# A change to a kernel

A Trainium2 kernel in Tile. Each change is traced through the code before it is run; then its result is given, and at the end why.

## The inputs

From the reference program:

~~~python
kernel_name = 'mk_conv_preact_d2_conv_nchw256_23fb9d'
~~~

The reference program's inputs, by name, type and shape:

~~~text
x: float32 [16, 256, 64, 64]
L0_conv_base_kernel: float32 [8, 32, 32, 3, 3]
L0_conv_ap_w1: float32 [64, 256]
L0_conv_ap_b1: float32 [64]
L0_conv_ap_w2: float32 [8, 64]
L0_conv_ap_b2: float32 [8]
L0_conv_meta_w1: float32 [64, 256]
L0_conv_meta_b1: float32 [64]
L0_conv_meta_w2: float32 [256, 64]
L0_conv_meta_b2: float32 [256]
L1_conv_Wq: float32 [256, 256]
L1_conv_bq: float32 [256]
L1_conv_Wkv: float32 [512, 256]
L1_conv_bkv: float32 [512]
L1_conv_Wproj: float32 [256, 256]
L1_conv_bproj: float32 [256]
L1_conv_dwc_w: float32 [32, 1, 5, 5]
L1_conv_dwc_b: float32 [32]
L1_conv_scale_param: float32 [1, 1, 256]
~~~

## The kernel

This version passes the check below. Parts that the changes do not touch are left out, as marked.

~~~python
import math
from contextlib import ExitStack
import concourse.bass as bass
import concourse.tile as tile
from concourse import mybir
from concourse.bass import ts
from concourse._compat import with_exitstack
F32 = mybir.dt.float32
AF = mybir.ActivationFunctionType
ALU = mybir.AluOpType
AX = mybir.AxisListType
PSUM = bass.MemoryType.PSUM
P = 128
C = 256
H = W = 64
N = H * W
HID = 64
NH, HD = 8, 32
CH = 512
NCH = N // CH
# ... lines 21 to 29 stand in the diff
KR, KC = BR + 4, BC + 4
KS = KC + 1
KP = KR * KS - 1
NV = 6
EPS_GN = 1e-5
EPS = 1e-6
KB = HD * 9
KW = 2 * KB + 2 * P
K_ID, K_G8, K_GM, K_CG, K_SG, K_SEL, K_END = 0, 128, 256, 260, 278, 296, 424
@with_exitstack
def conv_attention(ctx: ExitStack, tc: tile.TileContext, x, consts, kw, b1, w2, b2, b2r,
                   wkv, wq, brow, srow, wp, bp, dwb, band, out):
    nc = tc.nc
    B = x.shape[0]
# ... lines 44 to 50 stand in the diff
    op = pool("outs", 2)
    sp = pool("stats", 2)
    rotp = pool("rot", 1)
    wtp = pool("wt", 1)
    dcp = pool("scratch1", 1, space=bass.MemoryType.DRAM)
    ps = pool("ps", 5, space=PSUM)
    psk = pool("psk", 1, space=PSUM)
    pss = pool("pss", 1, space=PSUM)
    def const(name, shape, src=None):
        t = cp.tile(shape, F32, tag=name, name=name)
        if src is not None:
            nc.sync.dma_start(t, src)
        return t
    def bank(name):
        return ps.tile([P, CH], F32, tag="bank", name=name)
    def halves(a):
        return a.rearrange("(t p) n -> p t n", p=P)
# ... lines 68 to 87 stand in the diff
    gmask = ct[:, K_GM:K_GM + 4]
    cgrid = ct[:, K_CG:K_CG + 18]
    sgrid = ct[:, K_SG:K_SG + 18]
    sel = ct[:, K_SEL:K_SEL + P]
    b1_t = const("b1", [HID, 2], b1)
    w2_t = const("w2", [HID, 2 * C], w2)
    b2_t = const("b2", [P, 2], b2)
    b2r_t = const("b2r", [P, 2, HD], b2r)
    mhalf = const("mhalf", [P, 2])
    nc.gpsimd.memset(mhalf, -0.5)
    phalf = const("phalf", [P, 2])
# ... lines 99 to 105 stand in the diff
        nc.gpsimd.memset(v[:, :, HD, :], 1.0)
        vbuf.append(v)
    def gn_coefs(st, b, which):
# ... lines 109 to 149 stand in the diff
        pmod = pa[:, 2:].rearrange("p (t o) -> p t o", t=2)
        for t in range(2):
            for j in range(4):
# ... lines 153 to 159 stand in the diff
        nc.vector.tensor_add(mod, pmod, b2r_t)
# ... lines 161 to 183 stand in the diff
            hat = rotp.tile([P, 3, 18], F32, tag="hat", name=f"hat_{b}_{t}")
            nc.vector.tensor_scalar(hat[:, 0, :], u, -1.0, 0.0, ALU.mult, ALU.max)
# ... lines 186 to 191 stand in the diff
            nc.vector.tensor_scalar(hat[:, :, 9:18], hat[:, :, 9:18], a[:, t:t + 1], None, ALU.mult)
            nc.vector.tensor_mul(
                mix.rearrange("p n (y x) -> p n y x", y=3),
                hy.unsqueeze(3).to_broadcast([P, 9, 3, 3]),
                hx.unsqueeze(2).to_broadcast([P, 9, 3, 3]),
# ... lines 197 to 239 stand in the diff
                nc.sync.dma_start(d[:, :, W:CROWS], src[:, :, 0:hi])
            elif hi > N:
                nc.gpsimd.tensor_copy(d[:, :, CROWS - W:CROWS], mean)
# ... lines 243 to 254 stand in the diff
                r, dx = divmod(k, 3)
                to, of = max(0, 1 - dx), max(0, dx - 1)
                n = W - abs(dx - 1)
                for j in range(4):
                    for q in range(4):
                        nc.tensor.matmul(
                            pcs[q].rearrange("p (r w) -> p r w", w=W)[ts(j, HD), :, to:to + n],
                            lhsT=wt[ts(q, HD), j, k, :],
                            rhs=g[ts(q, HD), j, r:r + ROWS, of:of + n],
# ... lines 264 to 284 stand in the diff
    band_t = const("band", [KP, HD, BR * BC], band)
    eps_t = const("eps", [P, C])
    wscr = dcp.tile([P, 2, 3 * C], F32, tag="wraw", name="wraw")
    bscr = dcp.tile([1, 3 * C], F32, tag="braw", name="braw")
    wl = {}
    for name, src, bsrc in (("kv", wkv, brow[C:3 * C]), ("q", wq, brow[0:C])):
# ... lines 291 to 297 stand in the diff
        wsp.tile([P, C], F32, tag=k, name=f"soft{n}") for n, k in enumerate(("wkv", "wq", "bkv", "bq"))
    )
    sw = rp.tile([P, C], F32, tag="r1", name="soft4")
    nc.sync.dma_start(inv_t, srow.partition_broadcast(P))
    nc.scalar.activation(sa, inv_t, AF.Abs)
    nc.scalar.activation(se, sa, AF.Exp, scale=-1.0)
    nc.vector.tensor_scalar(su, se, 1.0, None, ALU.add)
    nc.scalar.activation(sa, su, AF.Ln)
    nc.vector.tensor_scalar(su, su, -1.0, None, ALU.add)
    nc.vector.tensor_scalar(sw, su, 1e-30, None, ALU.max)
    nc.vector.reciprocal(sw, sw)
    nc.vector.tensor_mul(sa, sa, sw)
    nc.vector.tensor_scalar(su, su, 0.0, None, ALU.is_equal)
    nc.vector.tensor_add(sa, sa, su)
    nc.vector.tensor_mul(sa, sa, se)
    nc.vector.tensor_scalar(inv_t, inv_t, 0.0, None, ALU.max)
    nc.vector.tensor_add(inv_t, inv_t, sa)
    nc.vector.reciprocal(inv_t, inv_t)
    nc.vector.tensor_scalar(eps_t, inv_t, EPS, None, ALU.mult)
    for (w, br), lo in zip(wl.values(), (0, 2 * C)):
        for t in range(2):
            nc.vector.tensor_mul(w[:, t, 0:C], w[:, t, 0:C], inv_t)
        nc.vector.tensor_mul(br[:, 0:C], br[:, 0:C], inv_t[0:1])
        n = w.shape[2]
        nc.sync.dma_start(wscr[:, :, lo:lo + n], w)
        nc.sync.dma_start(bscr[:, lo:lo + n], br)
    pb = pss.tile([P, 2], F32, tag="small", name="pb")
    for co in range(2):
        for t in range(2):
            nc.tensor.matmul(pb[:, co:co + 1], lhsT=wp_t[:, t, ts(co, P)], rhs=dwb_t[:, t:t + 1],
                             start=t == 0, stop=t == 1)
    nc.vector.tensor_add(bp_t, bp_t, pb)
    vpad = [dcp.tile([BC, H + 4, NJ, C], F32, tag=f"vpad{n}", name=f"vpad{n}") for n in range(2)]
    zt = xp.tile([BC * NJ, 2, C], F32, tag="x", name="zero")
    nc.gpsimd.memset(zt, 0.0)
    for v in vpad:
        for k in range(BC):
            for y in (0, H + 2):
# ... lines 336 to 399 stand in the diff
                nc.tensor.matmul(
                    pkv[hh],
                    lhsT=r[:, j, ts(hh, P)],
                    rhs=vbuf[n % NV][:, j, :, 4 * hh:4 * hh + 4],
                    start=T == 0, stop=T == NT - 1,
                )
        if n == NT // 2 - 1:
            kvx = sp.tile([P, 2, HD + 1, 4], F32, tag="kvx", name=f"kvx_{b}", bufs=1)
            for hh in range(2):
                nc.vector.tensor_mul(kvx[:, hh], pkv[hh], gmask.unsqueeze(1).to_broadcast([P, HD + 1, 4]))
            state[b]["kvx"] = kvx
    def load_blocks(b, n):
        quarter, c = divmod(n, KC)
        k, J = (c - 2) % BC, (c - 2) // BC
        lo, hi = max(0, -J), min(NJ, NJ - J)
        R = NR // 4 * quarter
        v = vpad[b % 2]
        at = ((k * (H + 4) + BR * R) * NJ + lo + J) * C
        nc.sync.dma_start(
            vh[c:KP:KS, ts(quarter % 2, NR // 4), lo:hi, :].rearrange("p R J n -> p R (J n)"),
            bass.AP(v.tensor, v.offset + at, [[NJ * C, KR], [BR * NJ * C, NR // 4], [1, (hi - lo) * C]]),
        )
    def depthwise(b, half, c):
        if c == 0:
            state[b]["fm"] = fmp.tile([P, 16, C], F32, tag="fm", name=f"fm_{b}_{half}")
        fm = state[b]["fm"]
        vb = vh.rearrange("p R (m j) (c h) -> p R m j c h", j=4, h=NH)
        pd = bank(f"pd_{b}_{half}_{c}").rearrange("p (k n) -> p k n", k=4)
        for k in range(4):
            for j in range(4):
                nc.tensor.matmul(
                    pd[ts(j, HD), k, :].rearrange("p (R m h) -> p R m h", R=4, m=4),
                    lhsT=band_t[:, c + k, :],
                    rhs=vb[:, :, :, j, c + k, :],
                    start=True, stop=True,
                    tile_position=(0, HD * j),
# ... lines 436 to 500 stand in the diff
                    py[:, co].rearrange("p y (J c) -> p J y c", c=BC),
                    lhsT=wp_t[:, t, ts(co, P)],
# ... lines 503 to 591 stand in the diff
    from concourse.bass_utils import run_bass_kernel_spmd
    a = {k.replace("L0_conv_", "").replace("L1_conv_", ""): np.asarray(v) for k, v in inputs.items()}
    x = a["x"]
    B = x.shape[0]
    p = np.arange(P)
    grid = np.arange(3, dtype=np.float32) - 1
    yy, xx = (v.ravel() for v in np.meshgrid(grid, grid, indexing="ij"))
    consts = np.concatenate(
        [
            np.eye(P),
            (p[:, None] // 8 == p[None, :] // 8) / 8.0,
            p[:, None] // HD == np.arange(4)[None, :],
            np.tile(np.concatenate([xx, yy]), (P, 1)),
            np.tile(np.concatenate([yy, -xx]), (P, 1)),
# ... lines 606 to 609 left out
    def by_channel(v):
        return v.reshape(NH, HD, *v.shape[1:]).swapaxes(0, 1).reshape(v.shape)
    def by_half(v):
        return v.reshape(2, P, -1).swapaxes(0, 1).reshape(P, -1)
    def column(v):
        return v.reshape(2, P).T
    wkv, bkv = a["Wkv"], a["bkv"]
    band = np.zeros((KR, KS, HD, BR, BC), np.float32)
    for r in range(BR):
        for c in range(BC):
            band[r:r + 5, c:c + 5, :, r, c] = a["dwc_w"][:, 0].transpose(1, 2, 0)
    arrays = {
        "x": x.reshape(B, C, N),
        "consts": consts,
        "kw": np.concatenate([by_half(a["base_kernel"].transpose(0, 2, 1, 3, 4).reshape(C, KB)),
                              by_half(np.concatenate([a["ap_w1"], a["meta_w1"]]).T)], axis=1),
        "b1": np.stack([a["ap_b1"], a["meta_b1"]], axis=1),
        "w2": np.concatenate([np.repeat(a["ap_w2"].T, HD, axis=1), a["meta_w2"].T], axis=1),
        "b2": column(np.repeat(a["ap_b2"], HD)),
        "b2r": np.repeat(a["meta_b2"].reshape(2, 4, 1, HD), HD, axis=2).reshape(2, P, HD).swapaxes(0, 1),
        "wkv": np.concatenate([wkv[:C], by_channel(wkv[C:])]).T,
        "wq": a["Wq"].T,
        "brow": np.concatenate([a["bq"], bkv[:C], by_channel(bkv[C:])]),
        "srow": a["scale_param"].reshape(C),
        "wp": by_channel(a["Wproj"].T),
        "bp": column(a["bproj"]),
        "dwb": column(np.repeat(a["dwc_b"], NH)),
        "band": band.reshape(KR * KS, HD, BR * BC)[:KP],
# ... lines 638 to 640 left out
    args = [
        nc.dram_tensor(k, v.shape, mybir.dt.from_np(v.dtype), kind="ExternalInput").ap()
        for k, v in arrays.items()
    ]
    out = nc.dram_tensor("out", (B, C, N), F32, kind="ExternalOutput").ap()
# ... lines 646 to 648 left out
    return r.results[0]["out"].reshape(x.shape)
~~~

## The check

Each version is built for the chip and then run in the instruction-level simulator with its race detector on. The run must end, and the outputs must be finite and agree with the reference within bounds. A version can fail by a data race, a semaphore race, a deadlock, NaN or inf, wrong values, a read of memory that it has not written, or a refusal by the build. The simulator fills memory that was never written with NaN and refuses most reads of bytes that still belong to an earlier tile. Tile gives a tile its slot at its first write; tiles of one tag take their slots in the order in which the code first writes them, while other ready work may be reordered; a deadlock over slots is found when the kernel is built. The race detector takes semaphore waits and drains, with what follows from them, as order. Queue order serves between TensorE's matmuls and transposes, except in the row-tile case below; on another engine it does not order a compute instruction's write after an earlier compute instruction's read, whatever the distance. It also counts as data races, when nothing orders them, two engines on one PSUM bank and 32-partition quadrant, reads included; two matmuls from different row tiles of one tiling mode into one bank and quadrant; and two Pool instructions in which different Q7 cores both read or both write the same 16 partitions, the cores being counted from each operand's start partition. A wait on an engine's compute instruction covers its earlier compute instructions. Most reads of SBUF or PSUM bytes last written under another tensor's name are refused, padding included.

## Change 1, to the kernel above

~~~diff
--- before.py
+++ after.py
@@ -21,9 +21,8 @@
 NT = N // P
 ROWS = CH // W
 LATE, LEAD = 3, 3
-UNITS = {4: 1, 8: 2, 12: 3}
-STATS = 9
-NXB = 2
+UNITS, SECOND = {3: 1, 7: 2, 11: 3}, 9
+STATS = {3: (0, 1), 5: (2,), 7: (3, 4), 9: (5, 6), 11: (7,)}
 CROWS = CH + 2 * W
 BR, BC = 8, 4
 NR, NJ = H // BR, W // BC
@@ -44,7 +43,7 @@
     def pool(name, bufs, **kw):
         return ctx.enter_context(tc.tile_pool(name=name, bufs=bufs, **kw))
     cp = pool("const", 1)
-    xp = pool("xin", 11)
+    xp = pool("xin", 12)
     fmp = pool("fm", 1)
     wsp = pool("ws", 1)
     rp = pool("rows", 2)
@@ -68,20 +67,25 @@
     state = {}
     def load_stats(b, i):
         if i == 0:
-            state[b] = {"x": {}, "st": sp.tile([P, 2, NCH, 6], F32, tag="st0", name=f"st0_{b}", bufs=1)}
+            state[b] = {"x": {}, "k": {}, "xs": {},
+                        "st": sp.tile([P, 2, NCH, 6], F32, tag="st0", name=f"st0_{b}", bufs=1)}
             if b > 1:
-                state[b]["xs"] = wsp.tile([P, 2, CH], F32, tag="wkv", name=f"xs_{b}")
+                state[b]["xw"] = wsp.tile([P, 2, CH], F32, tag="wkv", name=f"xs_{b}")
         if b > 1:
-            xt = state[b]["xs"]
+            xt = state[b]["xw"]
             for t in range(2):
                 nc.sync.dma_start(xt[:, t, :], x[b, ts(t, P), ts(i, CH)])
         else:
             xt = xp.tile([P, 2, CH], F32, tag="x", name=f"xs_{b}_{i}")
             nc.sync.dma_start(xt, halves(x[b])[:, :, ts(i, CH)])
+        state[b]["xs"][i] = xt
+    def take_stats(b, i):
+        xt = state[b]["xs"].pop(i)
         for t in range(2):
             nc.vector.bn_stats(state[b]["st"][:, t, i, :], xt[:, t, :])
     for i in range(NCH):
         load_stats(0, i)
+        take_stats(0, i)
     ct = const("consts", [P, K_END], consts)
     ident = ct[:, K_ID:K_ID + P]
     g8 = ct[:, K_G8:K_G8 + P]
@@ -99,7 +103,11 @@
     nc.gpsimd.memset(phalf, 0.5)
     pi2 = const("pi2", [P, 1])
     nc.gpsimd.memset(pi2, math.pi / 2)
-    xbuf = [const(f"xr{n}", [P, 4, CROWS]) for n in range(NXB)]
+    xbuf = [const("xr", [P, 4, CROWS])]
+    xbuf.append(fmp.tile([P, 16, C], F32, tag="fm", name="xr_first").rearrange("p T n -> p (T n)")
+                [:, 0:4 * CROWS].rearrange("p (g n) -> p g n", g=4))
+    def rows_of(b, u):
+        return xbuf[u % 2 if b == 0 else 0]
     vbuf = []
     for n in range(NV):
         v = const(f"v{n}", [P, 2, HD + 1, NH])
@@ -109,41 +117,46 @@
         mv = sp.tile([P, 2, 2], F32, tag="mv", name=f"mv{which}_{b}")
         for t in range(2):
             nc.vector.bn_aggr(mv[:, t, :], st[:, t])
+        yield
         mean, var = mv[:, :, 0], mv[:, :, 1]
         co = sp.tile([P, 5, 2], F32, tag=f"co{which}", name=f"co{which}_{b}")
         a, pooled, d, v, m = (co[:, k, :] for k in range(5))
         pm = pss.tile([P, 2], F32, tag="small", name=f"pm{which}_{b}")
         nc.tensor.matmul(pm, lhsT=g8, rhs=mean, start=True, stop=True)
-        yield
         nc.vector.tensor_copy(m, pm)
         nc.vector.tensor_sub(d, mean, m)
         nc.vector.tensor_mul(v, d, d)
         nc.vector.tensor_add(v, v, var)
+        yield
         pv = pss.tile([P, 2], F32, tag="small", name=f"pv{which}_{b}")
         nc.tensor.matmul(pv, lhsT=g8, rhs=v, start=True, stop=True)
-        yield
         vs = sp.tile([P, 2], F32, tag="vs", name=f"vs{which}_{b}")
         nc.vector.tensor_scalar(vs, pv, EPS_GN, None, ALU.add)
         nc.gpsimd.tensor_tensor(a, vs, mhalf, ALU.pow)
+        yield
         if which == 0:
             nc.vector.tensor_mul(pooled, d, a)
         return a, pooled, m
     def load_kernels(b):
         state[b]["kw"] = xp.tile([P, KW], F32, tag="x", name=f"kw_{b}")
         nc.sync.dma_start(state[b]["kw"], kw)
-    def modulate(b):
+    def prepare(b):
+        a, pooled, mean = yield from gn_coefs(state[b]["st"], b, 0)
         kw_t = state[b]["kw"]
         w1_t = kw_t[:, 2 * KB:KW].rearrange("p (t n) -> p t n", t=2)
-        a, pooled, mean = yield from gn_coefs(state[b]["st"], b, 0)
+        gm = rotp.tile([P, 2, 4], F32, tag="gm", name=f"gm_{b}")
+        for t in range(2):
+            nc.vector.tensor_scalar(gm[:, t, :], gmask, mean[:, t:t + 1], None, ALU.mult)
+        yield
         ph = pss.tile([HID, 2], F32, tag="small", name=f"ph_{b}")
         for k in range(2):
             for t in range(2):
                 nc.tensor.matmul(ph[:, k:k + 1], lhsT=w1_t[:, t, ts(k, HID)], rhs=pooled[:, t:t + 1],
                                  start=t == 0, stop=t == 1)
-        yield
         h = sp.tile([HID, 2], F32, tag="h", name=f"h_{b}")
         nc.vector.tensor_add(h, ph, b1_t)
         nc.vector.tensor_scalar(h, h, 0.0, None, ALU.max)
+        yield
         pa = pss.tile([P, 2 + 2 * HD], F32, tag="small", name=f"pa_{b}")
         for k in range(2):
             nc.tensor.matmul(pa[:, k:k + 1], lhsT=w2_t[:, ts(k, P)], rhs=h[:, 0:1], start=True, stop=True)
@@ -153,7 +166,6 @@
                 nc.tensor.matmul(pmod[ts(j, HD), t, :], lhsT=h[:, 1:2].to_broadcast([HID, HD]),
                                  rhs=w2_t[:, C + HD * (4 * t + j):C + HD * (4 * t + j + 1)], start=True, stop=True,
                                  tile_position=(0, HD * j))
-        yield
         z = sp.tile([P, 2], F32, tag="z", name=f"z_{b}")
         nc.vector.tensor_add(z, pa[:, 0:2], b2_t)
         mod = rotp.tile([P, 2, HD], F32, tag="mod", name=f"mod_{b}")
@@ -161,23 +173,21 @@
         nc.scalar.activation(mod, mod, AF.Tanh, scale=0.5)
         cs = sp.tile([P, 3, 2], F32, tag="cs", name=f"cs_{b}")
         nc.scalar.activation(cs[:, 2, :], z, AF.Tanh)
-        nc.vector.tensor_scalar(mod, mod, 0.5, 0.5, ALU.mult, ALU.add)
         nc.scalar.activation(cs[:, 0, :], cs[:, 2, :], AF.Sin, bias=pi2, scale=math.pi / 4)
         nc.scalar.activation(cs[:, 1, :], cs[:, 2, :], AF.Sin, scale=math.pi / 4)
-        state[b]["gn0"] = (a, mean, cs, mod, kw_t)
-    def rotate(b):
-        a, mean, cs, mod, kw_t = state[b]["gn0"]
-        wt = wtp.tile([P, 4, 9, HD], F32, tag="wt", name=f"wt_{b}")
+        yield
         edge = wtp.tile([P, NH], F32, tag="edge", name=f"edge_{b}")
-        shift = wtp.tile([P, 2, 4], F32, tag="shift", name=f"shift_{b}")
-        gm = rotp.tile([P, 2, 4], F32, tag="gm", name=f"gm_{b}")
-        for t in range(2):
-            nc.vector.tensor_scalar(gm[:, t, :], gmask, mean[:, t:t + 1], None, ALU.mult)
         pe = pss.tile([P, NH], F32, tag="small", name=f"pedge_{b}")
         nc.tensor.matmul(pe, lhsT=sel, rhs=gm.rearrange("p t j -> p (t j)"), start=True, stop=True)
         nc.vector.tensor_copy(edge, pe)
         state[b]["edge"] = edge
-        for t in range(2):
+        nc.vector.tensor_scalar(mod, mod, 0.5, 0.5, ALU.mult, ALU.add)
+        yield
+        wt = wtp.tile([P, 4, 9, HD], F32, tag="wt", name=f"wt_{b}")
+        shift = wtp.tile([P, 2, 4], F32, tag="shift", name=f"shift_{b}")
+        state[b]["wt"], state[b]["shift"] = wt, shift
+        mixes, bases, rots, sums = [], [], [], []
+        def weights(t):
             u = rotp.tile([P, 18], F32, tag="u", name=f"u_{b}_{t}")
             nc.vector.tensor_scalar(u, cgrid, cs[:, 0, t:t + 1], None, ALU.mult)
             nc.vector.scalar_tensor_tensor(u, sgrid, cs[:, 1, t:t + 1], u, ALU.mult, ALU.add)
@@ -186,6 +196,7 @@
             nc.vector.tensor_scalar(hat[:, 2, :], u, 0.0, None, ALU.max)
             nc.vector.tensor_add(u, hat[:, 0, :], hat[:, 2, :])
             nc.vector.tensor_scalar(hat[:, 1, :], u, -1.0, 1.0, ALU.mult, ALU.add)
+            yield
             mix = rotp.tile([P, 9, 9], F32, tag="mix", name=f"mix_{b}_{t}")
             hx = hat[:, :, 0:9].rearrange("p k n -> p n k")
             hy = hat[:, :, 9:18].rearrange("p k n -> p n k")
@@ -197,43 +208,66 @@
             )
             base = kw_t[:, ts(t, KB)].rearrange("p (o q) -> p o q", q=9)
             nc.gpsimd.tensor_mul(base, base, mod[:, t].unsqueeze(2).to_broadcast([P, HD, 9]))
-            rot = rotp.tile([P, 9, HD], F32, tag="rotw", name=f"rot_{b}_{t}", bufs=2)
-            for n in range(3):
-                tmp = xp.tile([P, 3, HD, 9], F32, tag="x", name=f"rtmp_{b}_{t}_{n}")
-                nc.gpsimd.tensor_mul(
-                    tmp,
-                    mix[:, 3 * n:3 * n + 3, :].unsqueeze(2).to_broadcast([P, 3, HD, 9]),
-                    base.unsqueeze(1).to_broadcast([P, 3, HD, 9]),
-                )
-                nc.vector.tensor_reduce(rot[:, 3 * n:3 * n + 3], tmp, AX.X, ALU.add)
-                if n < 2:
-                    yield
+            rots.append(rotp.tile([P, 9, HD], F32, tag="rotw", name=f"rot_{b}_{t}", bufs=2))
+            mixes.append(mix)
+            bases.append(base)
+        def products(t, n):
+            tmp = xp.tile([P, 3, HD, 9], F32, tag="x", name=f"rtmp_{b}_{t}_{n}")
+            nc.gpsimd.tensor_mul(
+                tmp,
+                mixes[t][:, 3 * n:3 * n + 3, :].unsqueeze(2).to_broadcast([P, 3, HD, 9]),
+                bases[t].unsqueeze(1).to_broadcast([P, 3, HD, 9]),
+            )
+            return tmp
+        def reduce(t, n, tmp):
+            nc.vector.tensor_reduce(rots[t][:, 3 * n:3 * n + 3], tmp, AX.X, ALU.add)
+        def finish(t):
             rs = rotp.tile([P, 3, HD], F32, tag="rsum", name=f"rsum_{b}_{t}")
-            nc.vector.tensor_reduce(rs, rot.rearrange("p (r x) o -> p x o r", x=3), AX.X, ALU.add)
-            nc.vector.tensor_add(rot[:, 4], rot[:, 4], sel[:, 0:HD])
-            for j in range(4):
+            nc.vector.tensor_reduce(rs, rots[t].rearrange("p (r x) o -> p x o r", x=3), AX.X, ALU.add)
+            sums.append(rs)
+            nc.vector.tensor_add(rots[t][:, 4], rots[t][:, 4], sel[:, 0:HD])
+        def spread(t, js):
+            for j in js:
                 for q in (t, 2 + t):
-                    nc.scalar.copy(wt[ts(q, HD), j], rot[ts(j, HD)])
-            yield
+                    nc.scalar.copy(wt[ts(q, HD), j], rots[t][ts(j, HD)])
+        def shifts(t):
             pb = pss.tile([P, 3], F32, tag="small", name=f"pbias_{b}_{t}")
             for j in range(4):
                 for dx in range(3):
-                    nc.tensor.matmul(pb[ts(j, HD), dx:dx + 1], lhsT=rs[:, dx, :], rhs=gm[:, t, j:j + 1],
+                    nc.tensor.matmul(pb[ts(j, HD), dx:dx + 1], lhsT=sums[t][:, dx, :], rhs=gm[:, t, j:j + 1],
                                      start=True, stop=True, tile_position=(0, HD * j))
             nc.vector.tensor_copy(shift[:, t, 0:3], pb)
             nc.vector.tensor_reduce(shift[:, t, 3:4], shift[:, t, 0:3], AX.X, ALU.add)
             nc.vector.tensor_scalar(shift[:, t, 3:4], shift[:, t, 3:4], -1.0, None, ALU.mult)
-        state[b]["wt"], state[b]["shift"] = wt, shift
-    def prepare(b):
-        yield from modulate(b)
+        yield from weights(0)
         yield
-        yield from rotate(b)
+        for t in range(2):
+            for n in range(3):
+                tmp = products(t, n)
+                if n == 0 and t == 1:
+                    spread(0, (2, 3))
+                    shifts(0)
+                yield
+                reduce(t, n, tmp)
+                if n == 0 and t == 0:
+                    yield from weights(1)
+                if n == 2:
+                    finish(t)
+                    yield
+                    spread(t, (0, 1))
+                    if t == 0:
+                        continue
+                    yield
+                    spread(1, (2, 3))
+                    shifts(1)
+                else:
+                    yield
     def load_rows(b, u):
         for q in range(4):
             i, t = 2 * u + q // 2, q % 2
             src = x[b, ts(t, P)].rearrange("(g c) n -> c g n", g=4)
             lo, hi = CH * i - W, CH * (i + 1) + W
-            d = xbuf[u % NXB][ts(q, HD)]
+            d = rows_of(b, u)[ts(q, HD)]
             mean = state[b]["edge"][ts(q, HD), ts(t, 4)].unsqueeze(2).to_broadcast([HD, 4, W])
             if lo < 0:
                 nc.gpsimd.tensor_copy(d[:, :, 0:W], mean)
@@ -243,12 +277,10 @@
                 nc.sync.dma_start(d[:, :, 0:CROWS - W], src[:, :, lo:N])
             else:
                 nc.sync.dma_start(d, src[:, :, lo:hi])
-    def conv0(b, u):
-        wt, shift = state[b]["wt"], state[b]["shift"]
-        if u == 0:
-            state[b]["st1"] = sp.tile([P, 2, NCH, 6], F32, tag="st1", name=f"st1_{b}")
-        g = xbuf[u % NXB].rearrange("p g (r w) -> p g r w", w=W)
-        pcs = [bank(f"pc_{b}_{u}_{q}") for q in range(4)]
+    def convolve(b, u):
+        wt = state[b]["wt"]
+        g = rows_of(b, u).rearrange("p g (r w) -> p g r w", w=W)
+        pcs = state[b]["pc"] = [bank(f"pc_{b}_{u}_{q}") for q in range(4)]
         order = (4, 3, 5, 1, 0, 2, 7, 6, 8)
         with tc.manual_schedule(engines={mybir.EngineType.PE}):
             for k in order:
@@ -264,21 +296,25 @@
                             start=k == order[0], stop=k == order[-1],
                             tile_position=(HD * q, HD * j),
                         )
-        for s in range(2):
-            i = 2 * u + s
-            xt = state[b]["x"][i] = xp.tile([P, 2, CH], F32, tag="x", name=f"x_{b}_{i}")
-            for t in range(2):
-                nc.scalar.activation(xt[:, t, :], pcs[2 * s + t], AF.Identity, bias=shift[:, t, 3:4])
-                e = xt[:, t, :].rearrange("p (r w) -> p r w", w=W)[:, :, 0:W:W - 1]
-                nc.vector.tensor_add(e, e, shift[:, t, 0:3:2].unsqueeze(1).to_broadcast([P, ROWS, 2]))
-                nc.vector.bn_stats(state[b]["st1"][:, t, i, :], xt[:, t, :])
+    def evict(b, u, q):
+        i, t = 2 * u + q // 2, q % 2
+        if t == 0:
+            state[b]["x"][i] = xp.tile([P, 2, CH], F32, tag="x", name=f"x_{b}_{i}")
+        nc.scalar.activation(state[b]["x"][i][:, t, :], state[b]["pc"][q], AF.Identity,
+                             bias=state[b]["shift"][:, t, 3:4])
+    def settle(b, u, q):
+        i, t = 2 * u + q // 2, q % 2
+        if u == 0 and q == 0:
+            state[b]["st1"] = sp.tile([P, 2, NCH, 6], F32, tag="st1", name=f"st1_{b}")
+        xt, shift = state[b]["x"][i], state[b]["shift"]
+        e = xt[:, t, :].rearrange("p (r w) -> p r w", w=W)[:, :, 0:W:W - 1]
+        nc.vector.tensor_add(e, e, shift[:, t, 0:3:2].unsqueeze(1).to_broadcast([P, ROWS, 2]))
+        nc.vector.bn_stats(state[b]["st1"][:, t, i, :], xt[:, t, :])
     load_kernels(0)
-    for _ in modulate(0):
+    for _ in prepare(0):
         pass
-    for _ in rotate(0):
-        pass
-    for n in range(NXB):
-        load_rows(0, n)
+    for u in range(2):
+        load_rows(0, u)
     wp_t = const("wp", [P, 2, C], halves(wp))
     bp_t = const("bp", [P, 2], bp)
     dwb_t = const("dwb", [P, 2], dwb)
@@ -291,7 +327,7 @@
         n = src.shape[1]
         w = xp.tile([P, 2, n], F32, tag="x", name=f"wl{name}")
         nc.sync.dma_start(w, halves(src))
-        br = rp.tile([1, n], F32, tag="r0", name=f"bl{name}", bufs=4)
+        br = rp.tile([1, n], F32, tag="r0", name=f"bl{name}", bufs=5)
         nc.sync.dma_start(br, bsrc.unsqueeze(0))
         wl[name] = (w, br)
     inv_t, sa, se, su = (
@@ -336,64 +372,84 @@
                 nc.sync.dma_start(v[k, y:y + 2].rearrange("y j n -> j y n"), zt[0:NJ])
     vh = const("vh", [KP, NR // 2, NJ, C])
     nc.gpsimd.memset(vh, 0.0)
-    def fold(b, name):
+    def fold_load(b, name):
         lo, n = (0, 2 * C) if name == "kv" else (2 * C, C)
-        a, m = state[b]["gn1"]
         w = wsp.tile([P, 2, n], F32, tag=f"w{name}", name=f"w{name}_{b}")
         nc.sync.dma_start(w, wscr[:, :, lo:lo + n])
         br = wsp.tile([P, n], F32, tag=f"b{name}", name=f"b{name}_{b}")
         nc.sync.dma_start(br, bscr[0, lo:lo + n].partition_broadcast(P))
-        for t in range(2):
-            nc.vector.tensor_scalar(w[:, t, :], w[:, t, :], a[:, t:t + 1], None, ALU.mult)
+        state[b][name] = (w, br)
+    def fold_scale(b, name):
+        w, _ = state[b][name]
+        for t in range(2):
+            nc.vector.tensor_scalar(w[:, t, :], w[:, t, :], state[b]["gn1"][0][:, t:t + 1], None, ALU.mult)
+    def fold_shift(b, name):
+        w, br = state[b][name]
+        n = br.shape[1]
         pb = bank(f"pb{name}_{b}")
         for t in range(2):
-            nc.tensor.matmul(pb[:, 0:n], lhsT=m[:, t:t + 1].to_broadcast([P, P]), rhs=w[:, t, :], start=t == 0, stop=t == 1)
+            nc.tensor.matmul(pb[:, 0:n], lhsT=state[b]["gn1"][1][:, t:t + 1].to_broadcast([P, P]), rhs=w[:, t, :],
+                             start=t == 0, stop=t == 1)
         nc.vector.tensor_sub(br, br, pb[:, 0:n])
-        state[b][name] = (w, br)
     def norm1(b):
         a, _, m = yield from gn_coefs(state[b]["st1"], b, 1)
         state[b]["gn1"] = (a, m)
-        fold(b, "kv")
+        fold_scale(b, "kv")
         yield
-    def focus(r, name, eng, inverse):
-        s = sp.tile([P, 4, 2], F32, tag="s", name=f"s_{name}", bufs=5)
-        s2, s6, f = s[:, 0, :], s[:, 1, :], s[:, 2, :]
-        nc.vector.scalar_tensor_tensor(r, r, 0.0, eps_t.unsqueeze(1).to_broadcast([P, 2, C]), ALU.max, ALU.add)
-        r2 = rp.tile([P, 2, C], F32, tag="r1", name=f"r2_{name}")
+        fold_shift(b, "kv")
+    def focus(r, name):
+        return {"r": r, "name": name, "s": sp.tile([P, 4, 2], F32, tag="s", name=f"s_{name}", bufs=5)}
+    def relu(f):
+        nc.vector.scalar_tensor_tensor(f["r"], f["r"], 0.0, eps_t.unsqueeze(1).to_broadcast([P, 2, C]),
+                                       ALU.max, ALU.add)
+    def squares(f, k):
+        if k == 0:
+            f["r2"] = rp.tile([P, 2, C], F32, tag="r1", name=f"r2_{f['name']}")
         for j in range(2):
-            nc.scalar.activation(r2[:, j, :], r[:, j, :], AF.Square, accum_out=s2[:, j:j + 1])
-        eng.tensor_mul(r, r2, r)
+            nc.scalar.activation(f["r2"][:, j, :], f["r"][:, j, :], AF.Square, accum_out=f["s"][:, k, j:j + 1])
+    def cube(f):
+        nc.gpsimd.tensor_mul(f["r"], f["r2"], f["r"])
+    def ratio(f, inverse):
+        s2, s6, q = (f["s"][:, k, :] for k in range(3))
+        over, under = (s6, s2) if inverse else (s2, s6)
+        nc.vector.reciprocal(q, under)
+        nc.vector.tensor_mul(q, q, over)
+    def root(f):
+        nc.gpsimd.tensor_tensor(f["s"][:, 3, :], f["s"][:, 2, :], phalf, ALU.pow)
+    def key_products(b, n, j):
+        w, _ = state[b]["kv"]
+        if j == 0:
+            r = rp.tile([P, 2, C], F32, tag="r0", name=f"rk_{b}_{n}", bufs=5)
+            state[b]["k"][n] = focus(r, f"k_{b}_{n}")
+            state[b]["k"][n]["pm"] = []
+        T = 2 * n + j
+        pm = bank(f"pk_{b}_{T}")
+        for t in range(2):
+            nc.tensor.matmul(pm, lhsT=state[b]["x"][n // 2][:, t, T % BC:CH:BC], rhs=w[:, t, :],
+                             start=t == 0, stop=t == 1)
+        state[b]["k"][n]["pm"].append(pm)
+    def key_bias(b, n, j):
+        _, br = state[b]["kv"]
+        f = state[b]["k"][n]
+        pm = f["pm"][j]
+        nc.vector.tensor_add(f["r"][:, j, :], pm[:, 0:C], br[:, 0:C])
+        if j == 1:
+            relu(f)
+        nc.vector.tensor_add(vbuf[n % NV][:, j, 0:HD, :].rearrange("p c h -> p (c h)"), pm[:, C:2 * C], br[:, C:2 * C])
+    def key_store(b, n):
         for j in range(2):
-            nc.scalar.activation(r2[:, j, :], r[:, j, :], AF.Square, accum_out=s6[:, j:j + 1])
-        over, under = (s6, s2) if inverse else (s2, s6)
-        nc.vector.reciprocal(f, under)
-        nc.vector.tensor_mul(f, f, over)
-        nc.gpsimd.tensor_tensor(s[:, 3, :], f, phalf, ALU.pow)
-        return s[:, 3, :]
-    def keys(b, n):
-        w, br = state[b]["kv"]
-        xt = state[b]["x"][n // 2]
-        v = vbuf[n % NV]
-        r = rp.tile([P, 2, C], F32, tag="r0", name=f"rk_{b}_{n}", bufs=4)
+            k, y = (2 * n + j) % BC, ROWS * (n // 2) + 2
+            nc.sync.dma_start(vpad[b % 2][k, y:y + ROWS].rearrange("y j n -> (y j) n"),
+                              vbuf[n % NV][:, j, 0:HD, :].rearrange("p c h -> p (c h)"))
+    def key_scale(b, n):
+        f = state[b]["k"][n]
         for j in range(2):
-            T = 2 * n + j
-            pm = bank(f"pk_{b}_{T}")
-            for t in range(2):
-                nc.tensor.matmul(pm, lhsT=xt[:, t, T % BC:CH:BC], rhs=w[:, t, :], start=t == 0, stop=t == 1)
-            nc.vector.tensor_add(r[:, j, :], pm[:, 0:C], br[:, 0:C])
-            nc.vector.tensor_add(v[:, j, 0:HD, :].rearrange("p c h -> p (c h)"), pm[:, C:2 * C], br[:, C:2 * C])
-            k, y = T % BC, ROWS * (n // 2) + 2
-            nc.sync.dma_start(vpad[b % 2][k, y:y + ROWS].rearrange("y j n -> (y j) n"),
-                              v[:, j, 0:HD, :].rearrange("p c h -> p (c h)"))
-        f = focus(r, f"k_{b}_{n}", nc.gpsimd, False)
-        for j in range(2):
-            nc.scalar.mul(r[:, j, :], r[:, j, :], f[:, j:j + 1])
-        state[b].setdefault("k", {})[n] = r
+            nc.scalar.mul(f["r"][:, j, :], f["r"][:, j, :], f["s"][:, 3, j:j + 1])
     def values(b, n):
         if n == 0:
             state[b]["pkv"] = [psk.tile([P, HD + 1, 4], F32, tag=f"kv{hh}", name=f"pkv{hh}_{b}") for hh in range(2)]
         pkv = state[b]["pkv"]
-        r = state[b]["k"].pop(n)
+        r = state[b]["k"].pop(n)["r"]
         for j in range(2):
             T = 2 * n + j
             for hh in range(2):
@@ -436,65 +492,69 @@
                 )
         nc.scalar.copy(fm[:, :, c * NH:(c + 4) * NH].rearrange("p T (k h) -> p k T h", k=4),
                        pd.rearrange("p k (T h) -> p k T h", h=NH))
-    def blocked(b, i, R):
-        xq = op.tile([P, 2, 2 * P], F32, tag="xq", name=f"xq_{b}_{i}_{R}", bufs=1)
+    def blocked(b, m):
+        i, R = divmod(m, 2)
+        xq = op.tile([P, 2, 2 * P], F32, tag="xq", name=f"xq_{b}_{m}")
         xt = state[b]["x"][i].rearrange("p t (y R J c) -> p t R J y c", y=BR, R=2, c=BC)
         for t in range(2):
             nc.scalar.copy(xq[:, t, :].rearrange("p (J y c) -> p J y c", y=BR, c=BC), xt[:, t, R])
-        return xq
-    def queries(b, i, R):
-        xq = blocked(b, i, R)
-        w, br = state[b]["q"]
-        name = f"{b}_{i}_{R}"
-        pq = bank(f"pq_{name}").rearrange("p (j n) -> p j n", j=2)
+        state[b]["xq"][m] = xq
+    def query_products(b, m):
+        xq, (w, _) = state[b]["xq"].pop(m), state[b]["q"]
+        pq = bank(f"pq_{b}_{m}").rearrange("p (j n) -> p j n", j=2)
         for j in range(2):
             for t in range(2):
                 nc.tensor.matmul(pq[:, j, :], lhsT=xq[:, t, ts(j, P)], rhs=w[:, t, :],
                                  start=t == 0, stop=t == 1)
-        r = rp.tile([P, 2, C], F32, tag="r0", name=f"rq_{name}", bufs=4)
-        nc.vector.tensor_add(r, pq, br.unsqueeze(1).to_broadcast([P, 2, C]))
-        return r, focus(r, f"q_{name}", nc.vector, True)
-    def turn(b, i, R, r3):
-        pt = bank(f"pt_{b}_{i}_{R}").rearrange("p (t j n) -> p t j n", t=2, j=2)
+        f = focus(rp.tile([P, 2, C], F32, tag="r0", name=f"rq_{b}_{m}", bufs=5), f"q_{b}_{m}")
+        f["pq"] = pq
+        state[b]["f"][m] = f
+    def query_bias(b, m):
+        f = state[b]["f"][m]
+        nc.vector.tensor_add(f["r"], f["pq"], state[b]["q"][1].unsqueeze(1).to_broadcast([P, 2, C]))
+        relu(f)
+    def turn(b, m):
+        pt = bank(f"pt_{b}_{m}").rearrange("p (t j n) -> p t j n", t=2, j=2)
         for j in range(2):
             for t in range(2):
-                nc.tensor.transpose(pt[:, t, j, :], r3[:, j, ts(t, P)], ident)
-        qT = op.tile([P, 2, 2, P], F32, tag="qT", name=f"qT_{b}_{i}_{R}", bufs=1)
-        nc.scalar.copy(qT, pt)
-        return qT
-    def attend(b, i, R, f, qT):
-        name = f"{b}_{i}_{R}"
-        kvx, fm = state[b]["kvx"], state[b]["fm"]
-        z = op.tile([P, 2, NH], F32, tag="zz", name=f"zz_{name}")
+                nc.tensor.transpose(pt[:, t, j, :], state[b]["f"][m]["r"][:, j, ts(t, P)], ident)
+        state[b]["pt"] = pt
+    def turned(b, m):
+        qT = op.tile([P, 2, 2, P], F32, tag="qT", name=f"qT_{b}_{m}", bufs=1)
+        nc.scalar.copy(qT, state[b]["pt"])
+        state[b]["qT"] = qT
+    def attend(b, m):
+        kvx, fm, qT = state[b]["kvx"], state[b]["fm"], state[b]["qT"]
+        factor = state[b]["f"].pop(m)["s"][:, 3, :]
+        z = op.tile([P, 2, NH], F32, tag="zz", name=f"zz_{b}_{m}")
         pns = []
         for j in range(2):
-            pn = psk.tile([P, HD + 1, NH], F32, tag=f"kv{j}", name=f"pn_{name}_{j}")
+            pn = psk.tile([P, HD + 1, NH], F32, tag=f"kv{j}", name=f"pn_{b}_{m}_{j}")
             for hh in range(2):
                 nc.tensor.matmul(pn[:, :, 4 * hh:4 * hh + 4], lhsT=qT[:, hh, j, :], rhs=kvx[:, hh],
                                  start=True, stop=True)
-            nc.vector.scalar_tensor_tensor(z[:, j, :], f[:, j:j + 1].to_broadcast([P, NH]), EPS, pn[:, HD, :],
+            nc.vector.scalar_tensor_tensor(z[:, j, :], factor[:, j:j + 1].to_broadcast([P, NH]), EPS, pn[:, HD, :],
                                            ALU.mult, ALU.add)
             pns.append(pn)
         nc.vector.reciprocal(z, z)
-        os = []
+        state[b]["o"] = []
         for j in range(2):
-            o = op.tile([P, HD, NH], F32, tag="o", name=f"o_{name}_{j}")
+            o = op.tile([P, HD, NH], F32, tag="o", name=f"o_{b}_{m}_{j}")
             nc.vector.tensor_mul(o, pns[j][:, 0:HD, :], z[:, j, :].unsqueeze(1).to_broadcast([P, HD, NH]))
             o = o.rearrange("p c h -> p (c h)")
-            nc.gpsimd.tensor_add(o, o, fm[:, 4 * (i % 4) + 2 * R + j, :])
-            os.append(o)
-        return os
-    def turn_back(b, i, R, os):
-        po = bank(f"po_{b}_{i}_{R}").rearrange("p (t j n) -> p t j n", t=2, j=2)
+            nc.gpsimd.tensor_add(o, o, fm[:, 2 * (m % NCH) + j, :])
+            state[b]["o"].append(o)
+    def turn_back(b, m):
+        po = bank(f"po_{b}_{m}").rearrange("p (t j n) -> p t j n", t=2, j=2)
         for j in range(2):
             for t in range(2):
-                nc.tensor.transpose(po[:, t, j, :], os[j][:, ts(t, P)], ident)
-        oT = op.tile([P, 2, 2 * P], F32, tag="oT", name=f"oT_{b}_{i}_{R}", bufs=1)
+                nc.tensor.transpose(po[:, t, j, :], state[b]["o"][j][:, ts(t, P)], ident)
+        oT = op.tile([P, 2, 2 * P], F32, tag="oT", name=f"oT_{b}_{m}", bufs=1)
         nc.scalar.copy(oT.rearrange("p t (j n) -> p t j n", j=2), po)
-        return oT
-    def project(b, i, R, oT):
-        xt = state[b]["x"][i].rearrange("p t (y R n) -> p t R y n", y=BR, R=2)
-        py = bank(f"py_{b}_{i}_{R}").rearrange("p (t y n) -> p t y n", t=2, y=BR)
+        state[b]["oT"] = oT
+    def project(b, m):
+        oT = state[b]["oT"]
+        py = bank(f"py_{b}_{m}").rearrange("p (t y n) -> p t y n", t=2, y=BR)
         for co in range(2):
             for t in range(2):
                 nc.tensor.matmul(
@@ -503,89 +563,224 @@
                     rhs=oT[:, t, :].rearrange("p (J y c) -> p J y c", y=BR, c=BC),
                     start=t == 0, stop=t == 1,
                 )
+        state[b]["py"] = py
+    def add_up(b, m):
+        i, R = divmod(m, 2)
+        xt = state[b]["x"][i].rearrange("p t (y R n) -> p t R y n", y=BR, R=2)
         for co in range(2):
-            nc.vector.scalar_tensor_tensor(xt[:, co, R], py[:, co], bp_t[:, co:co + 1], xt[:, co, R],
+            nc.vector.scalar_tensor_tensor(xt[:, co, R], state[b]["py"][:, co], bp_t[:, co:co + 1], xt[:, co, R],
                                            ALU.add, ALU.add)
+    def store(b, m):
+        i, R = divmod(m, 2)
         if R == 1:
             nc.sync.dma_start(halves(out[b])[:, :, ts(i, CH)], state[b]["x"].pop(i))
-    def attention(b, q, each):
-        o = {}
-        n = 2 * NCH
-        for p in range(n + 2):
-            if p - 1 in q:
-                qT = turn(b, (p - 1) // 2, (p - 1) % 2, q[p - 1][0])
-            if p + 1 < n:
-                q[p + 1] = queries(b, (p + 1) // 2, (p + 1) % 2)
-            each(p, 0)
-            if p - 2 in o:
-                oT = turn_back(b, (p - 2) // 2, p % 2, o.pop(p - 2))
-            if p - 1 in q:
-                o[p - 1] = attend(b, (p - 1) // 2, (p - 1) % 2, q.pop(p - 1)[1], qT)
-            if p >= 2:
-                project(b, (p - 2) // 2, p % 2, oT)
-            each(p, 1)
-    def convolve(b, u):
-        conv0(b, u)
-        if u + NXB < NCH // 2:
-            load_rows(b, u + NXB)
+    def more_stats(b, i):
+        take_stats(b, i)
+        if i + 1 < NCH:
+            load_stats(b, i + 1)
     for u in range(NCH // 2):
         convolve(0, u)
+        for q in range(4):
+            evict(0, u, q)
+            settle(0, u, q)
+        if u < 2:
+            load_rows(0, u + 2)
+    fold_load(0, "kv")
     for _ in norm1(0):
         pass
-    for b in range(B):
+    NP = NT // 2
+    def key_step(b, n, made):
+        k = state[b]["k"]
+        key_products(b, n, 0)
+        if n >= 2:
+            ratio(k[n - 2], False)
+            root(k[n - 2])
+        if n >= 1:
+            squares(k[n - 1], 0)
+            cube(k[n - 1])
+        if n >= 2:
+            key_scale(b, n - 2)
+        key_bias(b, n, 0)
+        next(made, None)
+        key_products(b, n, 1)
+        if n >= 1:
+            squares(k[n - 1], 1)
+        key_bias(b, n, 1)
+        if n >= LATE:
+            values(b, n - LATE)
+        next(made, None)
+    def between(b, more):
+        k, f = state[b]["k"], state[b]["f"]
+        query_products(b, 0)
+        if more:
+            convolve(b + 1, 0)
+        ratio(k[NP - 2], False)
+        root(k[NP - 2])
+        squares(k[NP - 1], 0)
+        cube(k[NP - 1])
+        key_scale(b, NP - 2)
+        query_bias(b, 0)
+        blocked(b, 2)
+        squares(k[NP - 1], 1)
+        ratio(k[NP - 1], False)
+        root(k[NP - 1])
+        key_scale(b, NP - 1)
+        squares(f[0], 0)
+        cube(f[0])
+        query_products(b, 1)
+        query_bias(b, 1)
+        for n in range(NP - LATE, NP):
+            values(b, n)
+        if more:
+            for q in range(4):
+                evict(b + 1, 0, q)
+        squares(f[0], 1)
+        squares(f[1], 0)
+        if more:
+            load_rows(b + 1, 1)
+            if b + 2 < B:
+                load_stats(b + 2, 0)
+        for c in range(0, HD, 4):
+            depthwise(b, 0, c)
+        if more:
+            for q in range(4):
+                settle(b + 1, 0, q)
+    def attention_step(b, p, chain):
         more = b + 1 < B
-        first = 0 if b == 0 else LEAD
-        start = 4 if b == 0 else LEAD
-        for n in range(first, NT // 2):
-            if n == first:
-                fold(b, "q")
-            keys(b, n)
-            if n >= LATE:
-                values(b, n - LATE)
-            if more and b == 0 and n < start:
-                for i in (2 * n, 2 * n + 1):
-                    load_stats(1, i)
-            if 6 <= n < 14:
-                load_blocks(b, 2 * n - 12)
-                load_blocks(b, 2 * n - 11)
-            if more and n >= start:
-                if n == start:
-                    load_kernels(b + 1)
-                    made = prepare(b + 1)
-                next(made, None)
-                if n in (12, 13):
-                    load_rows(b + 1, n - 12)
-        if more:
+        f = state[b]["f"]
+        n = p - NP + 1 if more else -1
+        u = UNITS.get(p - 1) if more else None
+        if p - 1 < NP:
+            ratio(f[p - 1], True)
+            root(f[p - 1])
+        if u:
+            evict(b + 1, u, 0)
+        if p >= 3:
+            add_up(b, p - 3)
+        if p - 1 < NP:
+            turn(b, p - 1)
+            turned(b, p - 1)
+        if u:
+            evict(b + 1, u, 1)
+            settle(b + 1, u, 0)
+            settle(b + 1, u, 1)
+        if p < NP:
+            cube(f[p])
+        if p + 1 < NP:
+            query_products(b, p + 1)
+            query_bias(b, p + 1)
+        if chain and p < NP - 1:
+            next(chain, None)
+        if n >= 0:
+            k = state[b + 1]["k"]
+            key_products(b + 1, n, 0)
+            key_products(b + 1, n, 1)
+            if n == 2:
+                ratio(k[0], False)
+                root(k[0])
+            if n >= 1:
+                squares(k[n - 1], 0)
+                cube(k[n - 1])
+            key_bias(b + 1, n, 0)
+            key_bias(b + 1, n, 1)
+        if u:
+            evict(b + 1, u, 2)
+        if p == SECOND:
+            for c in range(0, HD, 4):
+                depthwise(b, 1, c)
+            if b + 2 < B:
+                for i in STATS[p]:
+                    more_stats(b + 2, i)
+        if p >= 2:
+            turn_back(b, p - 2)
+        if u:
+            evict(b + 1, u, 3)
+        if p + 2 < NP:
+            blocked(b, p + 2)
+        if p < NP:
+            squares(f[p], 1)
+        if p + 1 < NP:
+            squares(f[p + 1], 0)
+        if n == 2:
+            key_scale(b + 1, 0)
+        if n >= 1:
+            squares(k[n - 1], 1)
+        if p - 1 < NP:
+            attend(b, p - 1)
+        if p >= 2:
+            project(b, p - 2)
+        if u:
+            settle(b + 1, u, 2)
+            settle(b + 1, u, 3)
+        if chain:
+            next(chain, None)
+        if p <= NCH:
+            load_blocks(b, 2 * p + 14)
+            load_blocks(b, 2 * p + 15)
+        if p >= 3:
+            store(b, p - 3)
+        if n >= 1:
+            key_store(b + 1, n - 1)
+        if more and p in UNITS:
+            u = UNITS[p]
+            convolve(b + 1, u)
+            if u < 3:
+                load_rows(b + 1, u + 1)
+        if b + 2 < B and p in STATS and p != SECOND:
+            for i in STATS[p]:
+                more_stats(b + 2, i)
+    with tc.manual_schedule():
+        fold_load(0, "q")
+        made = iter(())
+        for b in range(B):
+            more = b + 1 < B
+            state[b]["f"], state[b]["xq"] = {}, {}
+            for n in range(0 if b == 0 else LEAD, NP):
+                if b == 0 and n < 4:
+                    load_stats(1, 2 * n)
+                    load_stats(1, 2 * n + 1)
+                if b == 0 and n == 4:
+                    load_kernels(1)
+                    made = prepare(1)
+                key_step(b, n, made)
+                if b == 0 and n < 4:
+                    take_stats(1, 2 * n)
+                    take_stats(1, 2 * n + 1)
+                if n >= 1:
+                    key_store(b, n - 1)
+                if b > 0 and n == LEAD:
+                    fold_load(b, "q")
+                if n == 5:
+                    fold_scale(b, "q")
+                if n == 6:
+                    fold_shift(b, "q")
+                if 7 <= n < 15:
+                    load_blocks(b, 2 * n - 14)
+                    load_blocks(b, 2 * n - 13)
+                if more and n == 11:
+                    load_rows(b + 1, 0)
+                if n >= NP - 2:
+                    blocked(b, n - NP + 2)
+            key_store(b, NP - 1)
             for _ in made:
                 pass
-            convolve(b + 1, 0)
-        q = {0: queries(b, 0, 0)}
-        for c in range(0, HD, 4):
-            depthwise(b, 0, c)
-            if c % 8 == 4 and c // 8 < LATE:
-                values(b, NT // 2 - LATE + c // 8)
-        def each(p, late):
-            if late and p < 8:
-                load_blocks(b, 2 * p + 16)
-                load_blocks(b, 2 * p + 17)
-            if not late and p == 9:
-                for c in range(0, HD, 4):
-                    depthwise(b, 1, c)
-            if not more:
-                return
-            if p in (13, 14):
-                if p == 13 and not late:
-                    state[b]["next"] = norm1(b + 1)
-                next(state[b]["next"], None)
-            if not late:
-                if STATS <= p < STATS + NCH and b + 2 < B:
-                    load_stats(b + 2, p - STATS)
-                if p > 2 * NCH - 2:
-                    keys(b + 1, p - 2 * NCH + 1)
-            elif p in UNITS:
-                convolve(b + 1, UNITS[p])
-        attention(b, q, each)
-        del state[b]
+            between(b, more)
+            chain = None
+            for p in range(1, NP + 2):
+                if more and p == 12:
+                    fold_load(b + 1, "kv")
+                if more and p == 13:
+                    chain = norm1(b + 1)
+                    next(chain)
+                if b + 2 < B and p == NP - 1:
+                    made = prepare(b + 2)
+                    load_kernels(b + 2)
+                attention_step(b, p, chain if p >= 13 else None)
+                if p >= NP - 1:
+                    next(made, None)
+            add_up(b, NP - 1)
+            store(b, NP - 1)
+            del state[b]
 def kernel(**inputs):
     import numpy as np
     import concourse.bacc as bacc
~~~

### Trace

1. Hunks in order.
 - Constants: `UNITS`, `SECOND` and `STATS` replaced, `NXB` removed.
 - Pools: `xin` goes from 11 to 12 slots.
 - Statistics: `load_stats` split from `take_stats`; `xw` stays on tag `wkv`.
 - Row buffers: the second one now borrows tag `fm`.
 - `gn_coefs`: yields moved.
 - `modulate` and `rotate` merged into `prepare`, with `weights`, `products`, `reduce`, `finish`, `spread` and `shifts`; tags `gm`, `u`, `hat`, `mix`, `rotw`, `rsum`, `small` and `x`.
 - `conv0` split into `convolve`, `evict` and `settle`, on 4 of the 5 `bank` slots.
 - Tag `r0` goes to 5 slots, `xq` to 2; `fold`, `focus`, `keys` and `attention` split into pieces.
 - The driver for all batches now runs under `with tc.manual_schedule():`.

2. Space. `xin` gains 4096 B per partition, `r0` 2048 and `xq` 2048. One `xr` of 4*640*4 = 10240 B leaves the constants. `xr_first` fits the 16384 B of tag `fm`. The total shrinks.

3. Do the five `bank` slots suffice in code order?
 - `between`: `query_products(b, 0)` takes one and `convolve` four, which is 5. `query_bias(b, 0)` frees one before `query_products(b, 1)`.
 - Step p = 3 ends with `py` for m = 1 live plus four convolution banks, again 5.
 - Step 4 begins with `evict(..., 0)` and `add_up(b, 1)` before `turn` needs a bank.
 - `query_products` follows `evict` 1, `turn_back` follows `evict` 2, and `project` follows `evict` 3.
 The count never exceeds 5.

4. Do the 12 `x` slots suffice?
 - p = 4: eight tiles of b, two of u = 0 and two of u = 1 make 12.
 - p = 8: stores at p = 4 and 6 have freed two, giving 6+4+2 = 12.
 - p = 12: 4+6+2 = 12.
 - p = 15: 2+8 plus `kw` is 11.
 It fits exactly.

5. Is `r0` short in `between`? Keys 13, 14 and 15 are live, since `values` for 12 ran in key step 15. With queries 0 and 1 that makes 5 of 5, and the `values` loop then frees three. The `r1` tiles stay within their two slots: `squares(f[p], 1)` precedes `squares(f[p + 1], 0)`, so one is live at a time.

6. Is `norm1(b + 1)` finished before the first key product? At p = 13 it receives three `next` calls and at p = 14 two. Its pieces are aggregate, `pm`, `pv`, `fold_scale` and `fold_shift`: five. Keys begin at p = 15, so the order holds. `xw` on tag `wkv` is last read at p = 11 (i = 7), before `fold_load(b + 1, "kv")` at p = 12.

7. Are `vpad` rows stored before `load_blocks` reads them? Quarter 0 needs image rows to 17, which is key group 5; loading starts at n = 7 with group 6 stored. Quarter 1 needs group 9; loading starts at n = 11 with group 10 stored. Both are covered.

8. The single-slot tags of `prepare` remain. `rotp = pool("rot", 1)` is unchanged, and `mix = rotp.tile([P, 9, 9], F32, tag="mix", name=f"mix_{b}_{t}")` carries no `bufs`. So `mix_b_0` and `mix_b_1` share one slot. Who reads `mix_b_0` last? `products(0, 2)`, through `mixes[t][:, 3 * n:3 * n + 3, :]`. Who writes `mix_b_1` first? The second half of `weights(1)`, called by `if n == 0 and t == 0: yield from weights(1)`, that is, before `products(0, 1)` and `products(0, 2)`. The old `rotate` finished all three products of t = 0 before it wrote the next mix.

9. Does `prepare(0)` survive this? It runs outside the manual block. The mix_0_1 write is on VectorE and waits for the slot; the remaining products of t = 0 are on GpSimd, need only mix_0_0, base and an `x` tile, and may be scheduled ahead. That instance can resolve by reordering.

10. `prepare(1)` runs inside `with tc.manual_schedule():`, where code order is what the engines get. Pieces by `next`, two per key step from n = 4:
 - 1 to 3 are `gn_coefs`; 4 `gm`; 5 `ph`; 6 `pa`; 7 `edge`.
 - 8 is `weights(0)` first half; 9 is mix_1_0 (n = 8); 10 is `products(0, 0)`.
 - 11 is `reduce(0, 0)` with the hats of t = 1 (n = 9); 12 is the mix_1_1 write, at the end of key step 9.
 - 13 is `products(0, 1)` and 14 `reduce(0, 1)` (n = 10); 15 is `products(0, 2)` (n = 11).

11. Can GpSimd still reach `products(0, 2)` while VectorE stands at the mix_1_1 write? Key step 10 comes between them. It issues `ratio(k[8], False)` on VectorE, behind the mix write, and `root(k[8])` on GpSimd, which reads that ratio. The root stands ahead of `products(0, 2)` in GpSimd's order; the Trainium skill gives VectorE's queue as strict FIFO. So the mix_1_1 write waits for the release of mix_1_0, that release waits for `products(0, 2)`, that product stands behind `root(k[8])`, and the root waits for `ratio(k[8])`, behind the mix write. The cycle is closed. Under a single global code order it is shorter still: the slot's last reader lies after the writer.

12. Could the old mix be released early? A release depends on all accessors, and `products(0, 1)` and `products(0, 2)` both name `mixes[0]`. No spare slot exists in tag `mix`.

13. Other one-slot tags: `hat_b_0` and `u_b_0` are last read by the mix_b_0 write, before `weights(1)` starts. `rotw` has `bufs=2`. `rsum` for t = 0 is read by `shifts(0)` before `finish(1)`. Each `small` tile is read out in the piece that writes it. `wt`, `edge` and `shift` of the previous batch end by p = 12. Only `mix` overlaps.

14. Weighing: banks, `x`, `r0`, the folds and the block loads close by count. The `mix` overlap does not depend on timing, and it sits in code executed for batch 1 in fixed order. How the nested PE-only `manual_schedule` behaves is not shown and carries no weight here. The forecast is a slot deadlock, found when the kernel is built.

Verdict before the run: it deadlocks (chance of passing: 5 in 100).

### Result

The version deadlocked.

~~~text
DeadlockException: Deadlock detected!
Tile mix_1_1_1493 (needed by I-1495, InstTensorTensor from kernel.py::204) is waiting for a slot of tag 'mix' of pool 'rot' (bufs=1); all of that tag's slots are held by mix_1_0_1433.
If the tiles on a line above must be live at the same time, raise bufs= for their tag or give some of them another tag.
  line 841, in kernel: with tile.TileContext(nc) as tc:
~~~

## Trying a fix

Steps 8 to 11 found it: `mix_1_1_1493`, wanted by the `InstTensorTensor` I-1495, waits for tag `mix` of pool `rot` (`bufs=1`), held by `mix_1_0_1433`. Since `weights(1)` deliberately precedes the last products of `t = 0`, both mixes must live, so `mix` needs two slots.

~~~diff
--- before.py
+++ after.py
@@ -198,5 +198,5 @@
             nc.vector.tensor_scalar(hat[:, 1, :], u, -1.0, 1.0, ALU.mult, ALU.add)
             yield
-            mix = rotp.tile([P, 9, 9], F32, tag="mix", name=f"mix_{b}_{t}")
+            mix = rotp.tile([P, 9, 9], F32, tag="mix", name=f"mix_{b}_{t}", bufs=2)
             hx = hat[:, :, 0:9].rearrange("p k n -> p n k")
             hy = hat[:, :, 9:18].rearrange("p k n -> p n k")
~~~

With two slots the write of `mix_1_1` no longer waits for `products(0, 2)`, which breaks the cycle; a batch makes only two mixes, and those of the batch before are read by then. The slot holds 324 bytes per partition, against about 2048 freed by the other size changes. The counts for `bank`, `x`, `r0` and `xq` close. A race or second deadlock hidden in the long manual order remains the main risk. Chance of passing: 77 in 100.

The patched version passed the check.

The run confirms that one more slot for `mix` was the only thing missing for this check, the counts for `bank`, `x`, `r0` and `xq` included; the patched version was not run on a chip. The patch cures the fault. It adds no order and takes back nothing of the change: the second mix is still written ahead of the last products of `t = 0`. It gives up 324 bytes per partition before padding.

## Why change 1 failed

The deciding rule comes from Tile's release after all accessors: in code order that is kept, two tiles of a one-slot tag cannot be live together. Before change 1, `rotate` finished all three products of one `t` before it wrote the next `mix`, so one slot was enough.

On a chip. The build stops while the instructions are being ordered, so no program exists and nothing reaches a chip.

The trace in hindsight. The forecast was right. Step 8 decided it, by setting the last reader of `mix_b_0` after the first write of `mix_b_1`; steps 10 and 12 hold as well. One detail of step 13 is false: `u_b_0` is last read by the write of `hat[:, 1, :]`, one piece before the `mix_b_0` write, which reads `hat`; that step's conclusion stands.

Step 9 is inference: that `prepare(0)` resolves by reordering is not printed, though the message, naming batch 1, fits it. Step 11's long cycle is likewise not shown by the message. Since the patched version differs from the failing one in `bufs=2` alone, its pass settles the doubts closed in steps 3 to 7 and 13 for this check, and the one that step 14 left open over the nested `manual_schedule`.

To carry over. When code is reordered under a fixed schedule, list for each tag of n slots the first write and the last use of each tile, and check that at no first write n earlier tiles of the tag still have a use to come.
